# A change to a kernel

A Trainium2 kernel in raw Bass. Each change is traced through the code before it is run; then its result is given, and at the end why.

## The inputs

From the reference program:

~~~python
kernel_name = 'mk_adj_seq_d2_adj_512_8e23d1'
~~~

The reference program's inputs, by name, type and shape:

~~~text
x: float32 [128, 128, 512]
adj: float32 [128, 128, 128]
L0_gnn_W_q: float32 [512, 512]
L0_gnn_b_q: float32 [512]
L0_gnn_W_k: float32 [512, 512]
L0_gnn_b_k: float32 [512]
L0_gnn_W_v: float32 [512, 512]
L0_gnn_b_v: float32 [512]
L0_gnn_w_g: float32 [1024]
L0_gnn_b_g: float32 []
L1_gnn_Wq: float32 [512, 512]
L1_gnn_bq: float32 [512]
L1_gnn_Wk: float32 [512, 512]
L1_gnn_bk: float32 [512]
L1_gnn_Wc: float32 [512, 512]
L1_gnn_gamma: float32 [512]
L1_gnn_beta: float32 [512]
~~~

## The kernel

This version passes the check below. Parts that the changes do not touch are left out, as marked.

~~~python
from collections import namedtuple
from contextlib import ExitStack
import concourse.bass as bass
from concourse import mybir
P = 128
GRAPHS = 128
D = 512
HEADS = 8
HD = D // HEADS
C = D // P
GG = 4
NG = GRAPHS // GG
COLS = GG * P
# ... lines 14 to 18 left out
SCALE0 = float(HD) ** -0.5
SCALE1 = float(D) ** -0.5
BIG = 3.0e38
Iteration = namedtuple("Iteration", "t u p par l0 l1 second nxt")
def gnn_program(nc, xT, x, adj, wq, wk, wv, wqT1, wkT1, wc, bq0, bk0, bv0, wg, bg, bq1, bk1,
# ... lines 24 to 31 left out
    with ExitStack() as ctx:
        def sb(name, shape, dt=f32):
            return ctx.enter_context(nc.sbuf_tensor(name, shape, dt))
        def sem(name):
            return ctx.enter_context(nc.semaphore(name))
        w_hi = {n: sb(f"w{n}_hi", [P, C, D], f32r) for n in "qkvmc"}
        w_lo = {n: sb(f"w{n}_lo", [P, C, D], f32r) for n in "qkvmc"}
        xT_land = [sb(f"xT_land{i}", [P, C, COLS]) for i in range(2)]
        x_hi = sb("x_hi", [P, C, COLS], f32r)
        x_lo = sb("x_lo", [P, C, COLS], f32r)
        q_hi = sb("q_hi", [P, COLS], f32r)
        q_lo = sb("q_lo", [P, COLS], f32r)
# ... lines 44 to 48 left out
        x1T = sb("x1T", [P, C, COLS])
# ... lines 50 to 54 left out
        x1n = sb("x1n", [P, GG, D])
        xn = [sb(f"xn{i}", [P, D]) for i in range(2)]
        adj_sb = [sb(f"adj_sb{i}", [P, GG, P]) for i in range(2)]
        ln_adj = sb("ln_adj", [P, GG, P])
        bias0 = sb("bias0", [P, GG, P])
        mask = sb("mask", [P, GG, P], bf16)
        att1 = sb("att1", [P, GG, P])
        att1T_hi = sb("att1T_hi", [P, GG, P], f32r)
        att1T_lo = sb("att1T_lo", [P, GG, P], f32r)
        scratch = sb("scratch", [P, D])
# ... lines 65 to 70 left out
        ident = sb("ident", [P, P])
        cols = sb("cols", [P, 4 * C])
        bq0_c, bk0_c, bq1_c, bk1_c = (cols[:, C * i:C * (i + 1)] for i in range(4))
        consts = sb("consts", [P, 16])
        bg_c, nbg_c, r0_c, half_c, eps_c, eps1_c, minus_c = (consts[:, i:i + 1] for i in range(7))
        u1_c = consts[:, 8:8 + C]
        nbq0_c = consts[:, 12:12 + C]
        carrier = sb("carrier", [P, 2 * C + GG])
        a_c = sb("a_c", [P, GG])
        c_c = sb("c_c", [P, GG])
        r_c = sb("r_c", [P, GG])
        nmax = sb("nmax", [P, PAIR])
        sums = sb("sums", [P, PAIR])
        rcp = sb("rcp", [P, PAIR])
        stats1 = sb("stats1", [P, 3 * GG])
        nmax1, sums1, rcp1 = (stats1[:, GG * i:GG * (i + 1)] for i in range(3))
# ... lines 87 to 93 stand in the diff
                   dve_q=4, dve_k=4, dve_b=1, dve_max=2 * C, dve_rcp=2 * C, dve_v=4, dve_pv=4,
                   dve_x1=4, dve_a=4, dve_r=4, dve_mask=1, dve_sa=1, dve_sub=1, dve_max1=1,
                   dve_rcp1=1, dve_att1=1, dve_tp=1, dve_y=4, dve_res=4, dve_bn=4, dve_mean=4,
                   dve_x=4, act_x=4, pool_p=2 * C, pool_eps=4, pool_rstd=4, pool_nmr=4,
                   pool_gam=4, pool_out=4)
        s = {n: sem(n) for n in PER}
        s_xT = [sem(f"xT_loaded{i}") for i in range(2)]
        s_adj = [sem(f"adj_loaded{i}") for i in range(2)]
        s_xn = [sem(f"xn_loaded{i}") for i in range(2)]
        s_out = [sem(f"out_stored{i}") for i in range(GG)]
        s_wld = {n: sem(f"w{n}_loaded") for n in ("q", "k", "v", "q1", "k1", "c")}
        s_const = sem("const_loaded")
        s_zero = sem("pool_zeroed")
# ... lines 107 to 124 stand in the diff
            return [(w_hi[n][:, d, :], w_lo[n][:, d, :]) for d in range(C)]
        def act_cols(hi, lo):
            return [(hi[:, d, :], lo[:, d, :]) for d in range(C)]
# ... lines 128 to 131 left out
        def iterations(eng, body):
            def step(p, par, **kinds):
                t = 2 * p + par
                body(Iteration(**{**dict(t=t, u=t - 1, p=p, par=par, l0=True, l1=True, second=False,
                                         nxt=True), **kinds}))
            step(0, 0, l1=False)
            step(0, 1, second=True)
            with eng.Fori(1, NG // 2 - 1) as p:
                step(p, 0)
                step(p, 1)
            step(NG // 2 - 1, 0)
            step(NG // 2 - 1, 1, nxt=False)
            step(NG // 2, 0, l0=False, nxt=False)
        block = ctx.enter_context(nc.Block())
        @block.sync
        def _(sp):
            def load_xT(t, par):
                sp.dma_start(flat(xT_land[par]), xT[bass.ds(t * P, P), :]).then_inc(s_xT[par], 16)
            def load_adj(t, par):
# ... lines 151 to 159 stand in the diff
            sp.dma_start(v_sb[:, :, :], wk).then_inc(s_wld["k"], 16)
            load_xT(0, 0)
            for i in range(2):
                sp.dma_start(flat(probsT[i]), wv[:, 2 * i:2 * i + 2, :].rearrange("p a b -> p (a b)"))\
                  .then_inc(s_wld["v"], 16)
            sp.dma_start(bq0_c, bq0).then_inc(s_const, 16)
            sp.dma_start(bk0_c, bk0).then_inc(s_const, 16)
            sp.dma_start(bg_c, bg.to_broadcast([P, 1])).then_inc(s_const, 16)
            sp.dma_start(wg1_b[:, :], wg[:, 0:D].to_broadcast([P, D])).then_inc(s_const, 16)
            sp.dma_start(wg2_b[:, :], wg[:, D:2 * D].to_broadcast([P, D])).then_inc(s_const, 16)
            sp.dma_start(bv_b[:, :], bv0.to_broadcast([P, D])).then_inc(s_const, 16)
            sp.dma_start(gamma_b[:, :], gamma.to_broadcast([P, D])).then_inc(s_const, 16)
            sp.dma_start(beta_b[:, :], beta.to_broadcast([P, D])).then_inc(s_const, 16)
            load_adj(0, 0)
            load_xn(0, 0)
            load_xn(0, 1)
            sp.wait_ge(s["dve_a"], nth("dve_a", 0, 0))
# ... lines 177 to 183 stand in the diff
                if it.nxt:
                    if it.l1:
                        sp.wait_ge(s["dve_pv"], nth("dve_pv", u, 3))
                    else:
                        sp.wait_ge(s_wlo, 1)
                    load_xT(t + 1, 1 - it.par)
                    for g in range(2):
                        sp.wait_ge(s["dve_a"], nth("dve_a", t, g + 2))
                        load_xn(t + 1, g)
                    if it.l1:
                        sp.wait_ge(s["dve_mask"], nth("dve_mask", u))
                    load_adj(t + 1, 1 - it.par)
# ... lines 196 to 211 stand in the diff
        @block.tensor
# ... lines 213 to 223 stand in the diff
            for f in range(C):
                mm = nc.tensor.matmul(bank[5][:, 0:1], bk1_c[:, f:f + 1].to_broadcast([P, P]),
                                      bq1_c[:, f:f + 1], start=(f == 0), stop=(f == C - 1))
            for d in range(C):
                for f in range(C):
# ... lines 229 to 244 stand in the diff
                if g < 2 and second:
                    pe.wait_ge(s["dve_v"], nth("dve_v", t - 1, g + 2))
                if g >= 2:
                    pe.wait_ge(s["dve_v"], nth("dve_v", t, g - 2))
                hi_lo(bank[2 + g % 2][:, :], act_rows(x_hi, x_lo, g), w_rows("v")).then_inc(s["pe_v"], 1)
            def scores(t, c):
                pe.wait_ge(s["dve_q"], nth("dve_q", t, c))
                pe.wait_ge(s["dve_k"], nth("dve_k", t, c))
                for g in range(GG):
# ... lines 254 to 260 left out
                    mm = hi_lo(bank[4 + g // 2][:, (g % 2) * 2 * P:(g % 2 + 1) * 2 * P],
                               [(q_hi[:, cols_g], q_lo[:, cols_g])], [(k_hi[:, g, :], k_lo[:, g, :])])
                    if g % 2:
                        mm.then_inc(s["pe_s"], 1)
            def turn(t, c):
                for h in range(2):
                    pe.wait_ge(s["pool_p"], nth("pool_p", t, 2 * c + h))
                    for k in range(HALF):
                        mm = nc.tensor.transpose(bank[6 + h][:, k * P:(k + 1) * P],
                                                 probs[:, h * HALF + k, :], ident[:, :])
                    mm.then_inc(s["pe_t"], 1)
            def pv(t, c, b):
                for h in range(2):
                    pe.wait_ge(s["act_pt"], nth("act_pt", t, 2 * c + h))
                    if c == 0 and h == 0:
                        pe.wait_ge(s["dve_v"], nth("dve_v", t, GG - 1))
                    for g in range(2 * h, 2 * h + 2):
                        for e in range(2):
                            mm = nc.tensor.matmul(bank[b][e * HD:(e + 1) * HD, g * P:(g + 1) * P],
                                                  v_sb[:, g, c * P + e * HD:c * P + (e + 1) * HD],
                                                  probsT[c % 2][:, 2 * g + e, :], start=True, stop=True)
                mm.then_inc(s["pe_pv"], 1)
            def body(it):
# ... lines 284 to 301 stand in the diff
                    pe.wait_ge(s["act_pt"], nth("act_pt", u, 5))
                    turn(u, 3)
                if not last:
                    v(t, 1, first, second)
                if not first:
                    pv(u, 3, 6)
                if not last:
# ... lines 309 to 317 stand in the diff
                            pe.wait_ge(s["dve_v"], nth("dve_v", t, c + 2))
                        else:
                            pe.wait_ge(s["dve_res"], nth("dve_res", u - 1, c + 2))
                        if c == 0:
                            pe.wait_ge(s["dve_x1"], nth("dve_x1", u, 3))
                            if second:
                                pe.wait_ge(s_wlo, 8)
                    else:
                        pe.wait_ge(s["act_g"], nth("act_g", u, c - 2))
                    hi_lo(bank[2 + c % 2][:, :], w_cols("m", c), act_cols(x1_hi, x1_lo)).then_inc(s["pe_g"], 1)
                def xw(g):
                    if g == 0:
                        if not last:
                            pe.wait_ge(s["dve_k"], nth("dve_k", t, 1))
                        else:
                            pe.wait_ge(s["dve_k"], nth("dve_k", u, 3))
                    else:
                        pe.wait_ge(s["act_x1n"], nth("act_x1n", u, g - 1))
                    for d in range(C):
                        mm = nc.tensor.transpose(bank[1][:, d * P:(d + 1) * P],
                                                 x1T[:, d, g * P:(g + 1) * P], ident[:, :])
                    mm.then_inc(s["pe_x"], 1)
                def sa(c):
                    if c == 0:
                        if not last:
                            pe.wait_ge(s["dve_q"], nth("dve_q", t, 1))
                        else:
                            pe.wait_ge(s["dve_q"], nth("dve_q", u, 3))
                    pe.wait_ge(s["act_g"], nth("act_g", u, c))
                    for g in range(GG):
                        cols_g = slice(g * P, (g + 1) * P)
                        mm = nc.tensor.matmul(bank[0][:, cols_g], g_sb[c % 2][:, cols_g], x1T[:, c, cols_g],
                                              start=(c == 0 and g == 0), stop=(c == C - 1),
                                              skip_group_check=True)
                    if c == C - 1:
                        mm.then_inc(s["pe_sa"], 1)
                def yw(g):
# ... lines 355 to 358 left out
                    hi_lo(bank[2 + g % 2][:, :], act_rows(x1_hi, x1_lo, g), w_rows("c")).then_inc(s["pe_y"], 1)
                def cx(g, b):
                    pe.wait_ge(s["dve_y"], nth("dve_y", u, g))
                    hi_lo(bank[b][:, :], [(att1T_hi[:, g, :], att1T_lo[:, g, :])],
                          [(y_hi[g % 2][:, :], y_lo[g % 2][:, :])]).then_inc(s["pe_ctx"], 1)
                if not first:
# ... lines 365 to 368 left out
                if not last:
                    if not first:
# ... lines 371 to 373 left out
                if not first:
# ... lines 375 to 381 left out
                if not last:
                    scores(t, 1)
                if not first:
                    sa(3)
# ... lines 386 to 398 stand in the diff
                    else:
                        pe.wait_ge(s["dve_max"], nth("dve_max", u, 7))
                    pe.wait_ge(s["dve_att1"], nth("dve_att1", u))
                    for g in range(GG):
# ... lines 403 to 408 stand in the diff
                    pe.wait_ge(s["dve_tp"], nth("dve_tp", u))
                    if not last:
                        pe.wait_ge(s["dve_q"], nth("dve_q", t, 2))
# ... lines 412 to 414 left out
                    if not last:
                        pe.wait_ge(s["dve_k"], nth("dve_k", t, 2))
                    else:
                        pe.wait_ge(s["act_x1n"], nth("act_x1n", u, 3))
# ... lines 419 to 421 left out
                if not last:
                    pe.wait_ge(s["act_pt"], nth("act_pt", t, 2))
                    pv(t, 0, 6)
                    if not first:
                        pe.wait_ge(s["dve_tp"], nth("dve_tp", u))
# ... lines 427 to 438 stand in the diff
                    pe.wait_ge(s["dve_pv"], nth("dve_pv", t, 0))
                    pe.wait_ge(s["dve_pv"], nth("dve_pv", t, 1))
                    turn(t, 2)
                if not first:
                    cx(3, 3)
                if not last:
# ... lines 445 to 448 left out
        def _(act):
            act.wait_ge(s_wld["q"], 16)
            nc.scalar.activation(w_hi["q"][:, :, :], xT_land[1][:, :, :], ACT.Copy, scale=-SCALE0)\
# ... lines 452 to 465 stand in the diff
            def log_adj(t, loads, par):
                act.wait_ge(s_adj[par], 16 * loads)
# ... lines 468 to 490 stand in the diff
                    for k in range(h * HALF, (h + 1) * HALF):
                        op = nc.scalar.activation(probs[:, k, :], probs[:, k, :], ACT.Exp,
                                                  bias=nmax[:, k:k + 1], scale=-1.0,
                                                  accum_out=sums[:, k:k + 1])
                    op.then_inc(s["act_exp"], 1)
            def turned(t, c):
                for h in range(2):
                    act.wait_ge(s["pe_t"], nth("pe_t", t, 2 * c + h))
                    nc.scalar.activation(probsT[c % 2][:, h * HALF:(h + 1) * HALF, :]
                                         .rearrange("p a b -> p (a b)"),
                                         bank[6 + h][:, :], ACT.Copy).then_inc(s["act_pt"], 1)
            def x1hi(t, c):
                act.wait_ge(s["dve_pv"], nth("dve_pv", t, c))
                nc.scalar.activation(x1_hi[:, c, :], x1T[:, c, :], ACT.Copy).then_inc(s["act_x1"], 1)
            def body(it):
                t, u = it.t, it.u
                def g_out(c):
                    act.wait_ge(s["pe_g"], nth("pe_g", u, c))
                    nc.scalar.activation(g_sb[c % 2][:, :], bank[2 + c % 2][:, :], ACT.Identity,
                                         bias=u1_c[:, c:c + 1]).then_inc(s["act_g"], 1)
                def x1_out(g):
                    act.wait_ge(s["pe_x"], nth("pe_x", u, g))
                    if not it.second:
                        act.wait_ge(s_out[g], 16 * u)
                    nc.scalar.activation(x1n[:, g, :], bank[1][:, :], ACT.Copy).then_inc(s["act_x1n"], 1)
                def y_out(g):
                    act.wait_ge(s["pe_y"], nth("pe_y", u, g))
                    nc.scalar.activation(y_hi[g % 2][:, :], bank[2 + g % 2][:, :], ACT.Copy)\
                      .then_inc(s["act_y"], 1)
                def norm(g):
                    act.wait_ge(s["pool_nmr"], nth("pool_nmr", u, g))
# ... lines 522 to 534 stand in the diff
                    g_out(1)
                    x1_out(1)
                if it.l0:
                    turned(t, 0)
                if it.l1:
# ... lines 540 to 543 left out
                if it.l0:
                    exps(t, 1)
                if it.l1:
                    act.wait_ge(s["dve_max1"], nth("dve_max1", u))
                    for g in range(GG):
                        op = nc.scalar.activation(att1[:, g, :], att1[:, g, :], ACT.Exp,
                                                  bias=nmax1[:, g:g + 1], scale=-1.0,
                                                  accum_out=sums1[:, g:g + 1])
                    op.then_inc(s["act_exp1"], 1)
# ... lines 553 to 563 stand in the diff
                    norm(0)
                    y_out(3)
                    norm(1)
                if not it.l1:
                    act.wait_ge(s_wld["c"], 16)
                    nc.scalar.activation(w_hi["c"][:, :, :], x1T[:, :, :], ACT.Copy).then_inc(s_whi, 1)
                if it.l0:
# ... lines 571 to 592 stand in the diff
            nc.vector.memset(eps_c, EPS_ADJ)
# ... lines 594 to 602 stand in the diff
                                           op1=ALU.subtract).then_inc(s_wlo, 1)
# ... lines 604 to 609 stand in the diff
                op = nc.vector.tensor_tensor(w_lo["v"][:, half, :].rearrange("p a b -> p (a b)"),
                                             flat(probsT[i]),
                                             w_hi["v"][:, half, :].rearrange("p a b -> p (a b)").bitcast(f32),
                                             ALU.subtract)
# ... lines 614 to 622 stand in the diff
            dve.wait_ge(s_cst, 1)
            dve.wait_ge(s_zero, 1)
# ... lines 625 to 635 stand in the diff
                    op = nc.vector.scalar_tensor_tensor(
                        out=k_lo[r, :, e * P:(e + 1) * P],
# ... lines 638 to 643 stand in the diff
                  .then_inc(s["dve_v"], 1)
            def bias(t):
                dve.wait_ge(s["pe_cb"], nth("pe_cb", t))
                dve.wait_ge(s["act_ln"], nth("act_ln", t))
                for g in range(GG):
                    op = nc.vector.scalar_tensor_tensor(out=bias0[:, g, :], in0=bank[5][:, g * P:(g + 1) * P],
                                                        scalar=a_c[:, g:g + 1], in1=ln_adj[:, g, :],
                                                        op0=ALU.add, op1=ALU.subtract)
                op.then_inc(s["dve_b"], 1)
            def maxima(t, c):
                for h in range(2):
                    if c == 0 and h == 0:
                        dve.wait_ge(s["dve_b"], nth("dve_b", t))
                    carry_wait(s["pe_s"], nth("pe_s", t, 2 * c + h), 2 * c + h)
                    for k in range(h * HALF, (h + 1) * HALF):
                        op = nc.vector.tensor_tensor_reduce(
                            out=probs[:, k, :], in0=bank[4 + h][:, (k % HALF) * P:(k % HALF + 1) * P],
                            in1=bias0[:, k // 2, :], scale=1.0, scalar=BIG, op0=ALU.add, op1=ALU.min,
                            accum_out=nmax[:, k:k + 1])
                    op.then_inc(s["dve_max"], 1)
# ... lines 664 to 668 left out
            def residual0(t, c, b, par):
                dve.wait_ge(s["pe_pv"], nth("pe_pv", t, c))
                nc.vector.tensor_tensor(x1T[:, c, :], bank[b][:, :], xT_land[par][:, c, :], ALU.add)\
                  .then_inc(s["dve_pv"], 1)
            def x1lo(t, c):
# ... lines 674 to 688 stand in the diff
                                                   scale=-1.0, scalar=nbg_c, op0=ALU.mult, op1=ALU.add,
                                                   accum_out=a_c[:, g:g + 1])
# ... lines 691 to 707 stand in the diff
                def masked_scores():
                    par_u = 1 - it.par
                    dve.wait_ge(s["dve_r"], nth("dve_r", u, 3))
                    nc.vector.tensor_scalar(flat(mask), flat(adj_sb[par_u]), 0.0, None, ALU.not_equal)
                    nc.vector.tensor_scalar(scratch[:, :], flat(adj_sb[par_u]), 0.0, MASKED, ALU.is_equal,
                                            ALU.mult).then_inc(s["dve_mask"], 1)
                    dve.wait_ge(s["dve_mask"], nth("dve_mask", u))
                    dve.wait_ge(s["pe_sa"], nth("pe_sa", u))
                    for g in range(GG):
                        op = nc.vector.scalar_tensor_tensor(out=att1[:, g, :],
                                                            in0=bank[0][:, g * P:(g + 1) * P],
                                                            scalar=r_c[:, g:g + 1], in1=mask[:, g, :],
                                                            op0=ALU.add, op1=ALU.mult)
                    op.then_inc(s["dve_sa"], 1)
                    dve.wait_ge(s["dve_sa"], nth("dve_sa", u))
                    nc.vector.tensor_tensor(flat(att1), flat(att1), scratch[:, :], ALU.add)\
# ... lines 724 to 726 left out
                def attention1():
                    dve.wait_ge(s["act_exp1"], nth("act_exp1", u))
                    nc.vector.reciprocal(rcp1, sums1).then_inc(s["dve_rcp1"], 1)
                    dve.wait_ge(s["dve_rcp1"], nth("dve_rcp1", u))
                    for g in range(GG):
                        op = nc.vector.scalar_tensor_tensor(out=att1[:, g, :], in0=att1[:, g, :],
                                                            scalar=rcp1[:, g:g + 1], in1=mask[:, g, :],
                                                            op0=ALU.mult, op1=ALU.mult)
                    op.then_inc(s["dve_att1"], 1)
                def att1T_low():
                    dve.wait_ge(s["act_tp"], nth("act_tp", u))
                    nc.vector.tensor_tensor(flat(att1T_lo), bank[5][:, :], flat(att1T_hi).bitcast(f32),
                                            ALU.subtract).then_inc(s["dve_tp"], 1)
                def y_low(g):
                    dve.wait_ge(s["act_y"], nth("act_y", u, g))
                    nc.vector.tensor_tensor(y_lo[g % 2][:, :], bank[2 + g % 2][:, :],
                                            y_hi[g % 2][:, :].bitcast(f32), ALU.subtract)\
                      .then_inc(s["dve_y"], 1)
                def residual1(g, b):
                    dve.wait_ge(s["pe_ctx"], nth("pe_ctx", u, g))
                    nc.vector.tensor_tensor(x1n[:, g, :], bank[b][:, :], x1n[:, g, :], ALU.add)\
                      .then_inc(s["dve_res"], 1)
                    dve.wait_ge(s["dve_res"], nth("dve_res", u, g))
                    nc.vector.bn_stats(bnst[:, :], x1n[:, g, :]).then_inc(s["dve_bn"], 1)
# ... lines 751 to 757 stand in the diff
                if it.l0:
                    v_out(t, 0)
                    v_out(t, 1)
                if it.l1:
                    x1lo(u, 3)
                if it.l0:
                    maxima(t, 0)
# ... lines 765 to 771 stand in the diff
                if it.l0:
                    maxima(t, 1)
                if it.l1:
                    masked_scores()
# ... lines 776 to 791 stand in the diff
                    nc.vector.tensor_tensor(flat(w_lo["c"]), flat(x1T), flat(w_hi["c"]).bitcast(f32),
                                            ALU.subtract).then_inc(s_wlo, 1)
                    dve.wait_ge(s_wlo, 8)
                if it.l0:
                    residual0(t, 0, 6, it.par)
                    maxima(t, 2)
                    residual0(t, 1, 7, it.par)
# ... lines 799 to 816 stand in the diff
        @block.gpsimd
        def _(pool):
# ... lines 819 to 821 left out
            def probabilities(t, c):
                for h in range(2):
                    half = slice(h * HALF, (h + 1) * HALF)
                    pool.wait_ge(s["dve_rcp"], nth("dve_rcp", t, 2 * c + h))
                    nc.gpsimd.tensor_tensor(probs[:, half, :], probs[:, half, :],
                                            rcp[:, half].unsqueeze(2).to_broadcast([P, HALF, P]), ALU.mult)\
                        .then_inc(s["pool_p"], 1)
            def body(it):
                t, u = it.t, it.u
                def sigma(g):
                    pool.wait_ge(s["dve_mean"], nth("dve_mean", u, g))
                    nc.gpsimd.tensor_tensor(lnst[:, g, 0:1], lnst[:, g, 0:1], minus_c, ALU.mult)
                    nc.gpsimd.tensor_tensor(lnst[:, g, 3:4], lnst[:, g, 1:2], eps1_c, ALU.add)\
# ... lines 835 to 839 left out
                    nc.gpsimd.tensor_tensor(lnst[:, g, 3:4], lnst[:, g, 0:1], lnst[:, g, 2:3], ALU.mult)\
                        .then_inc(s["pool_nmr"], 1)
                def affine(g):
                    pool.wait_ge(s["act_nrm"], nth("act_nrm", u, g))
                    nc.gpsimd.tensor_tensor(x1n[:, g, :], x1n[:, g, :], gamma_b[:, :], ALU.mult)\
                        .then_inc(s["pool_gam"], 1)
                    pool.wait_ge(s["pool_gam"], nth("pool_gam", u, g))
                    nc.gpsimd.tensor_tensor(x1n[:, g, :], x1n[:, g, :], beta_b[:, :], ALU.add)\
# ... lines 848 to 899 left out
~~~

## The check

Each version is built for the chip and then run in the instruction-level simulator with its race detector on. The run must end, and the outputs must be finite and agree with the reference within bounds. A version can fail by a data race, a semaphore race, a deadlock, NaN or inf, wrong values, a read of memory that it has not written, or a refusal by the build. The simulator fills memory that was never written with NaN and refuses most reads of bytes that still belong to an earlier tile.

## Change 1, to the kernel above

~~~diff
--- before.py
+++ after.py
@@ -87,7 +87,7 @@
         bnst = sb("bnst", [P, 6])
         lnst = sb("lnst", [P, GG, 4])
         bank = [ctx.enter_context(nc.psum_tensor(f"bank{i}", [P, 512], f32)) for i in range(8)]
-        PER = dict(pe_qk=8, pe_cb=1, pe_s=8, pe_t=8, pe_v=4, pe_pv=4, pe_g=4, pe_x=4, pe_sa=1,
+        PER = dict(pe_q=4, pe_k=4, pe_cb=1, pe_s=8, pe_t=8, pe_v=4, pe_pv=4, pe_g=4, pe_x=4, pe_sa=1,
                    pe_y=4, pe_tp=1, pe_ctx=4,
                    act_q=4, act_k=4, act_exp=2 * C, act_pt=2 * C, act_x1=4, act_g=4, act_x1n=4,
                    act_y=4, act_ln=1, act_exp1=1, act_tp=1, act_nrm=4,
@@ -107,18 +107,20 @@
         s_whi = sem("act_w_hi")
         s_wlo = sem("dve_w_lo")
         s_m = sem("pe_m")
+        m_banks = (2, 3, 6, 7)
+        s_const1 = sem("const1_loaded")
         s_cst = sem("dve_const")
         s_half = sem("dve_half")
         def nth(name, t, k=0):
             return t * PER[name] + k + 1
         def hi_lo(out_ap, st, mv):
-            n = len(st)
-            for i in range(n):
-                (sh, sl), (mh, ml) = st[i], mv[i]
-                nc.tensor.matmul(out_ap, sh, mh, start=(i == 0), stop=False)
-                nc.tensor.matmul(out_ap, sh, ml, start=False, stop=False)
-                last = nc.tensor.matmul(out_ap, sl, mh, start=False, stop=(i == n - 1))
+            for i in range(len(st)):
+                last = hi_lo_part(out_ap, st[i], mv[i], i == 0, i == len(st) - 1)
             return last
+        def hi_lo_part(out_ap, st, mv, start, stop):
+            nc.tensor.matmul(out_ap, st[0], mv[0], start=start, stop=False)
+            nc.tensor.matmul(out_ap, st[0], mv[1], start=False, stop=False)
+            return nc.tensor.matmul(out_ap, st[1], mv[0], start=False, stop=stop)
         def w_cols(n, c):
             return [(w_hi[n][:, d, c * P:(c + 1) * P], w_lo[n][:, d, c * P:(c + 1) * P]) for d in range(C)]
         def w_rows(n):
@@ -151,9 +153,9 @@
                 sp.dma_start(adj_sb[par][:, :, :], adj_v[:, bass.ds(t * GG, GG), :]).then_inc(s_adj[par], 16)
             def load_xn(t, g):
                 sp.dma_start(xn[g % 2][:, :], x[bass.ds(t * COLS + g * P, P), :]).then_inc(s_xn[g % 2], 16)
-            sp.dma_start(ident[:, :], ident_in).then_inc(s_const, 16)
-            sp.dma_start(bq1_c, bq1).then_inc(s_const, 16)
-            sp.dma_start(bk1_c, bk1).then_inc(s_const, 16)
+            sp.dma_start(ident[:, :], ident_in).then_inc(s_const1, 16)
+            sp.dma_start(bq1_c, bq1).then_inc(s_const1, 16)
+            sp.dma_start(bk1_c, bk1).then_inc(s_const1, 16)
             sp.dma_start(x1T[:, :, :], wqT1).then_inc(s_wld["q1"], 16)
             sp.dma_start(x1n[:, :, :], wkT1).then_inc(s_wld["k1"], 16)
             sp.dma_start(xT_land[1][:, :, :], wq).then_inc(s_wld["q"], 16)
@@ -177,7 +179,7 @@
             load_xn(0, 2)
             sp.wait_ge(s["dve_a"], nth("dve_a", 0, 1))
             load_xn(0, 3)
-            sp.wait_ge(s_m, 1)
+            sp.wait_ge(s_m, C + 1)
             sp.dma_start(x1T[:, :, :], wc).then_inc(s_wld["c"], 16)
             def body(it):
                 t, u = it.t, it.u
@@ -196,16 +198,13 @@
                 def store(g):
                     sp.wait_ge(s["pool_out"], nth("pool_out", u, g))
                     sp.dma_start(out[bass.ds(u * COLS + g * P, P), :], x1n[:, g, :]).then_inc(s_out[g], 16)
-                if it.l1:
-                    store(0)
-                    store(1)
                 if it.nxt:
                     for g in range(2, 4):
                         sp.wait_ge(s["dve_a"], nth("dve_a", t + 1, g - 2))
                         load_xn(t + 1, g)
                 if it.l1:
-                    store(2)
-                    store(3)
+                    for g in range(GG):
+                        store(g)
             iterations(sp, body)
             for g in range(GG):
                 sp.wait_ge(s_out[g], 16 * NG)
@@ -213,11 +212,12 @@
         def _(pe):
             pe.wait_ge(s_wld["q1"], 16)
             pe.wait_ge(s_wld["k1"], 16)
-            pe.wait_ge(s_const, 16 * 11)
+            pe.wait_ge(s_const1, 16 * 3)
             for d in range(C):
                 for f in range(C):
-                    mm = nc.tensor.matmul(bank[d][:, :], x1T[:, f, d * P:(d + 1) * P], x1n[:, f, :],
+                    mm = nc.tensor.matmul(bank[m_banks[d]][:, :], x1T[:, f, d * P:(d + 1) * P], x1n[:, f, :],
                                           start=(f == 0), stop=(f == C - 1))
+                mm.then_inc(s_m, 1)
             for f in range(C):
                 mm = nc.tensor.matmul(bank[4][:, :], bk1_c[:, f:f + 1].to_broadcast([P, P]), x1T[:, f, :],
                                       start=(f == 0), stop=(f == C - 1))
@@ -229,16 +229,14 @@
                     mm = nc.tensor.matmul(bank[5][:, 1 + d:2 + d], x1n[:, f, d * P:(d + 1) * P],
                                           bq1_c[:, f:f + 1], start=(f == 0), stop=(f == C - 1))
             mm.then_inc(s_m, 1)
-            def qk(t, c, first):
-                if c == 0:
-                    if first:
-                        pe.wait_ge(s_wlo, 7)
-                        pe.wait_ge(s["dve_x"], nth("dve_x", t, C - 1))
-                    else:
-                        pe.wait_ge(s["dve_x"], nth("dve_x", t, C - 1))
-                        pe.wait_ge(s["dve_q"], nth("dve_q", t - 1, 3))
-                hi_lo(bank[0][:, :], w_cols("q", c), act_cols(x_hi, x_lo)).then_inc(s["pe_qk"], 1)
-                hi_lo(bank[1][:, :], w_cols("k", c), act_cols(x_hi, x_lo)).then_inc(s["pe_qk"], 1)
+            def project_k(t, c):
+                for d in range(C):
+                    if c == 0:
+                        pe.wait_ge(s["dve_x"], nth("dve_x", t, d))
+                    mm = hi_lo_part(bank[1][:, :], w_cols("k", c)[d], act_cols(x_hi, x_lo)[d], d == 0, d == C - 1)
+                mm.then_inc(s["pe_k"], 1)
+            def project_q(t, c):
+                hi_lo(bank[0][:, :], w_cols("q", c), act_cols(x_hi, x_lo)).then_inc(s["pe_q"], 1)
             def v(t, g, first, second):
                 if g < 2 and not first and not second:
                     pe.wait_ge(s["dve_res"], nth("dve_res", t - 2, g + 2))
@@ -284,18 +282,25 @@
                 t, u = it.t, it.u
                 first, second, last = not it.l1, it.second, not it.l0
                 if not last:
-                    qk(t, 0, first)
+                    if first:
+                        pe.wait_ge(s_wlo, 2)
+                    else:
+                        pe.wait_ge(s["dve_k"], nth("dve_k", t - 1, 3))
+                    project_k(t, 0)
+                    if not first:
+                        pe.wait_ge(s["dve_q"], nth("dve_q", t - 1, 3))
+                    project_q(t, 0)
                     if not first:
                         pe.wait_ge(s["dve_max"], nth("dve_max", t - 1, 2 * C - 1))
                     else:
-                        pe.wait_ge(s["dve_a"], nth("dve_a", t, 3))
                         pe.wait_ge(s_cst, 1)
-                    if not first:
-                        pe.wait_ge(s["dve_a"], nth("dve_a", t, 3))
+                    pe.wait_ge(s["dve_a"], nth("dve_a", t, 3))
                     for g in range(GG):
                         mm = nc.tensor.transpose(bank[5][:, g * P:(g + 1) * P],
                                                  c_c[:, g:g + 1].to_broadcast([P, P]), ident[:, :])
                     mm.then_inc(s["pe_cb"], 1)
+                    if first:
+                        pe.wait_ge(s_wlo, 7)
                     v(t, 0, first, second)
                 if not first:
                     pe.wait_ge(s["dve_pv"], nth("dve_pv", u, 2))
@@ -309,9 +314,8 @@
                     scores(t, 0)
                     v(t, 2, first, second)
                     v(t, 3, first, second)
-                    pe.wait_ge(s["dve_q"], nth("dve_q", t, 0))
-                    pe.wait_ge(s["dve_k"], nth("dve_k", t, 0))
-                    qk(t, 1, first)
+                    project_k(t, 1)
+                    project_q(t, 1)
                 def gw(c):
                     if c < 2:
                         if not last:
@@ -386,13 +390,11 @@
                     yw(0)
                     yw(1)
                 if not last:
-                    if first:
-                        pe.wait_ge(s["dve_q"], nth("dve_q", t, 1))
-                    else:
+                    if not first:
+                        pe.wait_ge(s["act_x1n"], nth("act_x1n", u, 3))
+                    project_k(t, 2)
+                    if not first:
                         pe.wait_ge(s["dve_sa"], nth("dve_sa", u))
-                        pe.wait_ge(s["act_x1n"], nth("act_x1n", u, 3))
-                    pe.wait_ge(s["dve_k"], nth("dve_k", t, 1))
-                    qk(t, 2, first)
                 if not first:
                     if not last:
                         pe.wait_ge(s["dve_max"], nth("dve_max", t, 3))
@@ -403,6 +405,7 @@
                         mm = nc.tensor.transpose(bank[5][:, g * P:(g + 1) * P], att1[:, g, :], ident[:, :])
                     mm.then_inc(s["pe_tp"], 1)
                 if not last:
+                    project_q(t, 2)
                     pe.wait_ge(s["act_pt"], nth("act_pt", t, 1))
                     turn(t, 1)
                 if not first:
@@ -427,12 +430,10 @@
                     scores(t, 2)
                     pe.wait_ge(s["act_pt"], nth("act_pt", t, 3))
                     pv(t, 1, 7)
-                    pe.wait_ge(s["dve_q"], nth("dve_q", t, 2))
-                    pe.wait_ge(s["dve_k"], nth("dve_k", t, 2))
                     if not first:
-                        pe.wait_ge(s["dve_res"], nth("dve_res", u, 0))
                         pe.wait_ge(s["dve_res"], nth("dve_res", u, 1))
-                    qk(t, 3, first)
+                    project_k(t, 3)
+                    project_q(t, 3)
                 if not first:
                     cx(2, 2)
                 if not last:
@@ -452,14 +453,19 @@
               .then_inc(s_whi, 1)
             act.wait_ge(s_wld["k"], 16)
             nc.scalar.activation(w_hi["k"][:, :, :], v_sb[:, :, :], ACT.Copy).then_inc(s_whi, 1)
+            def x_hi_chunk(par, c):
+                nc.scalar.activation(x_hi[:, c, :], xT_land[par][:, c, :], ACT.Copy).then_inc(s["act_x"], 1)
+            act.wait_ge(s_xT[0], 16)
+            for c in range(C):
+                x_hi_chunk(0, c)
             act.wait_ge(s_wld["v"], 32)
             for i in range(2):
                 op = nc.scalar.activation(w_hi["v"][:, 2 * i:2 * i + 2, :].rearrange("p a b -> p (a b)"),
                                           flat(probsT[i]), ACT.Copy)
             op.then_inc(s_whi, 1)
-            act.wait_ge(s_m, 1)
             for d in range(C):
-                nc.scalar.activation(w_hi["m"][:, d, :], bank[d][:, :], ACT.Copy, scale=-SCALE1)\
+                act.wait_ge(s_m, d + 1)
+                nc.scalar.activation(w_hi["m"][:, d, :], bank[m_banks[d]][:, :], ACT.Copy, scale=-SCALE1)\
                   .then_inc(s_whi, 1)
             act.wait_ge(s_cst, 1)
             act.wait_ge(s_zero, 1)
@@ -468,23 +474,18 @@
                 nc.scalar.activation(ln_adj[:, :, :], adj_sb[par][:, :, :], ACT.Ln,
                                      bias=eps_c).then_inc(s["act_ln"], 1)
             log_adj(0, 1, 0)
-            def x_hi_part(t, loads, par):
-                act.wait_ge(s_xT[par], 16 * loads)
-                for c in range(C):
-                    nc.scalar.activation(x_hi[:, c, :], xT_land[par][:, c, :], ACT.Copy)\
-                      .then_inc(s["act_x"], 1)
-            x_hi_part(0, 1, 0)
-            def qk_hi(t, c):
-                act.wait_ge(s["pe_qk"], nth("pe_qk", t, 2 * c))
-                nc.scalar.activation(q_hi[:, :], bank[0][:, :], ACT.Identity,
-                                     bias=nbq0_c[:, c:c + 1]).then_inc(s["act_q"], 1)
-                act.wait_ge(s["pe_qk"], nth("pe_qk", t, 2 * c + 1))
+            def k_high(t, c):
+                act.wait_ge(s["pe_k"], nth("pe_k", t, c))
                 for e in range(2):
                     r = slice(e * HD, (e + 1) * HD)
                     op = nc.scalar.activation(k_hi[r, :, e * P:(e + 1) * P],
                                               bank[1][r, :].rearrange("p (g j) -> p g j", g=GG),
                                               ACT.Identity, bias=bk0_c[r, c:c + 1])
                 op.then_inc(s["act_k"], 1)
+            def q_high(t, c):
+                act.wait_ge(s["pe_q"], nth("pe_q", t, c))
+                nc.scalar.activation(q_hi[:, :], bank[0][:, :], ACT.Identity,
+                                     bias=nbq0_c[:, c:c + 1]).then_inc(s["act_q"], 1)
             def exps(t, c):
                 for h in range(2):
                     act.wait_ge(s["dve_max"], nth("dve_max", t, 2 * c + h))
@@ -522,13 +523,15 @@
                     nc.scalar.activation(x1n[:, g, :], x1n[:, g, :], ACT.Identity,
                                          bias=lnst[:, g, 3:4], scale=lnst[:, g, 2:3]).then_inc(s["act_nrm"], 1)
                 if it.l0:
-                    qk_hi(t, 0)
+                    k_high(t, 0)
+                    q_high(t, 0)
                 if it.l1:
                     turned(u, 3)
                     x1hi(u, 3)
                 if it.l0:
                     exps(t, 0)
-                    qk_hi(t, 1)
+                    k_high(t, 1)
+                    q_high(t, 1)
                 if it.l1:
                     g_out(0)
                     x1_out(0)
@@ -553,11 +556,12 @@
                     y_out(0)
                     y_out(1)
                 if it.l0:
-                    qk_hi(t, 2)
+                    k_high(t, 2)
                 if it.l1:
                     act.wait_ge(s["pe_tp"], nth("pe_tp", u))
                     nc.scalar.activation(flat(att1T_hi), bank[5][:, :], ACT.Copy).then_inc(s["act_tp"], 1)
                 if it.l0:
+                    q_high(t, 2)
                     turned(t, 1)
                 if it.l1:
                     y_out(2)
@@ -571,22 +575,27 @@
                     x1hi(t, 0)
                     exps(t, 2)
                     x1hi(t, 1)
-                    qk_hi(t, 3)
+                    k_high(t, 3)
+                    q_high(t, 3)
                 if it.nxt:
-                    act.wait_ge(s["pe_qk"], nth("pe_qk", t, 2 * C - 1))
-                    x_hi_part(t + 1, it.p + 1 + it.par, 1 - it.par)
+                    act.wait_ge(s["pe_q"], nth("pe_q", t, C - 1))
+                    act.wait_ge(s_xT[1 - it.par], 16 * (it.p + 1 + it.par))
+                    x_hi_chunk(1 - it.par, 0)
+                    x_hi_chunk(1 - it.par, 1)
+                if it.l0:
+                    turned(t, 2)
+                if it.nxt:
+                    x_hi_chunk(1 - it.par, 2)
+                    x_hi_chunk(1 - it.par, 3)
+                if it.l0:
+                    exps(t, 3)
+                    x1hi(t, 2)
                 if it.l1:
                     norm(2)
-                if it.l0:
-                    turned(t, 2)
-                if it.l1:
                     norm(3)
                 if it.nxt:
                     act.wait_ge(s["dve_b"], nth("dve_b", t))
                     log_adj(t + 1, it.p + 1 + it.par, 1 - it.par)
-                if it.l0:
-                    exps(t, 3)
-                    x1hi(t, 2)
             iterations(act, body)
         @block.vector
         def _(dve):
@@ -594,9 +603,6 @@
             nc.vector.memset(eps1_c, EPS_LN)
             nc.vector.memset(minus_c, -1.0)
             nc.vector.memset(half_c, -0.5).then_inc(s_half, 1)
-            dve.wait_ge(s_const, 16 * 11)
-            nc.vector.tensor_scalar(nbq0_c, bq0_c, -SCALE0, None, ALU.mult)
-            nc.vector.tensor_scalar(nbg_c, bg_c, -1.0, None, ALU.mult)
             dve.wait_ge(s_whi, 1)
             nc.vector.scalar_tensor_tensor(out=flat(w_lo["q"]), in0=flat(xT_land[1]), scalar=-SCALE0,
                                            in1=flat(w_hi["q"]).bitcast(f32), op0=ALU.mult,
@@ -604,6 +610,15 @@
             dve.wait_ge(s_whi, 2)
             nc.vector.tensor_tensor(flat(w_lo["k"]), flat(v_sb), flat(w_hi["k"]).bitcast(f32),
                                     ALU.subtract).then_inc(s_wlo, 1)
+            def x_low_chunk(t, par, c):
+                dve.wait_ge(s["act_x"], nth("act_x", t, c))
+                nc.vector.tensor_tensor(x_lo[:, c, :], xT_land[par][:, c, :], x_hi[:, c, :].bitcast(f32),
+                                        ALU.subtract).then_inc(s["dve_x"], 1)
+            for c in range(C):
+                x_low_chunk(0, 0, c)
+            dve.wait_ge(s_const, 16 * 8)
+            nc.vector.tensor_scalar(nbq0_c, bq0_c, -SCALE0, None, ALU.mult)
+            nc.vector.tensor_scalar(nbg_c, bg_c, -1.0, None, ALU.mult)
             dve.wait_ge(s_whi, 3)
             for i in range(2):
                 half = slice(2 * i, 2 * i + 2)
@@ -614,9 +629,11 @@
             op.then_inc(s_wlo, 1)
             for d in range(C):
                 dve.wait_ge(s_whi, 4 + d)
-                nc.vector.scalar_tensor_tensor(out=w_lo["m"][:, d, :], in0=bank[d][:, :], scalar=-SCALE1,
+                nc.vector.scalar_tensor_tensor(out=w_lo["m"][:, d, :], in0=bank[m_banks[d]][:, :],
+                                               scalar=-SCALE1,
                                                in1=w_hi["m"][:, d, :].bitcast(f32), op0=ALU.mult,
                                                op1=ALU.subtract).then_inc(s_wlo, 1)
+            dve.wait_ge(s_m, C + 1)
             nc.vector.tensor_scalar(v1_b[:, :], bank[4][:, :], -SCALE1, None, ALU.mult)
             nc.vector.tensor_scalar(r0_c, bank[5][:, 0:1], -SCALE1, None, ALU.mult)
             nc.vector.tensor_scalar(u1_c, bank[5][:, 1:1 + C], -SCALE1, None, ALU.mult).then_inc(s_cst, 1)
@@ -625,11 +642,7 @@
             def carry_wait(semaphore, value, word):
                 dve.wait_ge(semaphore, value)
                 nc.vector.memset(carrier[0:1, word:word + 1], 0.0)
-            def qk_lo(t, c):
-                dve.wait_ge(s["act_q"], nth("act_q", t, c))
-                nc.vector.scalar_tensor_tensor(out=q_lo[:, :], in0=bank[0][:, :], scalar=nbq0_c[:, c:c + 1],
-                                               in1=q_hi[:, :].bitcast(f32), op0=ALU.add,
-                                               op1=ALU.subtract).then_inc(s["dve_q"], 1)
+            def k_low(t, c):
                 dve.wait_ge(s["act_k"], nth("act_k", t, c))
                 for e in range(2):
                     r = slice(e * HD, (e + 1) * HD)
@@ -638,6 +651,11 @@
                         in0=bank[1][r, :].rearrange("p (g j) -> p g j", g=GG), scalar=bk0_c[r, c:c + 1],
                         in1=k_hi[r, :, e * P:(e + 1) * P].bitcast(f32), op0=ALU.add, op1=ALU.subtract)
                 op.then_inc(s["dve_k"], 1)
+            def q_low(t, c):
+                dve.wait_ge(s["act_q"], nth("act_q", t, c))
+                nc.vector.scalar_tensor_tensor(out=q_lo[:, :], in0=bank[0][:, :], scalar=nbq0_c[:, c:c + 1],
+                                               in1=q_hi[:, :].bitcast(f32), op0=ALU.add,
+                                               op1=ALU.subtract).then_inc(s["dve_q"], 1)
             def v_out(t, g):
                 dve.wait_ge(s["pe_v"], nth("pe_v", t, g))
                 nc.vector.tensor_tensor(v_sb[:, g, :], bank[2 + g % 2][:, :], bv_b[:, :], ALU.add)\
@@ -674,15 +692,9 @@
                 dve.wait_ge(s["act_x1"], nth("act_x1", t, c))
                 nc.vector.tensor_tensor(x1_lo[:, c, :], x1T[:, c, :], x1_hi[:, c, :].bitcast(f32),
                                         ALU.subtract).then_inc(s["dve_x1"], 1)
-            def x_lo_part(t, par):
-                for c in range(C):
-                    dve.wait_ge(s["act_x"], nth("act_x", t, c))
-                    nc.vector.tensor_tensor(x_lo[:, c, :], xT_land[par][:, c, :],
-                                            x_hi[:, c, :].bitcast(f32), ALU.subtract)\
-                      .then_inc(s["dve_x"], 1)
-            def gates(t, loads):
-                for g in range(GG):
-                    dve.wait_ge(s_xn[g % 2], 16 * (loads + g // 2))
+            def gates(t, graphs):
+                for g in graphs:
+                    dve.wait_ge(s_xn[g % 2], 16 * (2 * t + 1 + g // 2))
                     if g > 0:
                         dve.wait_ge(s["dve_a"], nth("dve_a", t, g - 1))
                     nc.vector.tensor_tensor_reduce(out=scratch[:, :], in0=xn[g % 2][:, :], in1=wg1_b[:, :],
@@ -691,17 +703,17 @@
                     nc.vector.tensor_tensor_reduce(out=xn[g % 2][:, :], in0=xn[g % 2][:, :], in1=wg2_b[:, :],
                                                    scale=-1.0, scalar=0.0, op0=ALU.mult, op1=ALU.add,
                                                    accum_out=c_c[:, g:g + 1]).then_inc(s["dve_a"], 1)
-            gates(0, 1)
-            dve.wait_ge(s_xT[0], 16)
-            x_lo_part(0, 0)
+            gates(0, range(GG))
             def body(it):
                 t, u = it.t, it.u
                 def row_terms(g):
                     dve.wait_ge(s["act_x1n"], nth("act_x1n", u, g))
                     if g > 0:
                         dve.wait_ge(s["dve_r"], nth("dve_r", u, g - 1))
+                    elif it.nxt:
+                        dve.wait_ge(s["dve_a"], nth("dve_a", t + 1, 1))
                     else:
-                        dve.wait_ge(s["dve_a"], nth("dve_a", t if it.l0 else u, 3))
+                        dve.wait_ge(s["dve_a"], nth("dve_a", NG - 1, 3))
                     nc.vector.tensor_tensor_reduce(out=scratch[:, :], in0=x1n[:, g, :], in1=v1_b[:, :],
                                                    scale=1.0, scalar=r0_c, op0=ALU.mult, op1=ALU.add,
                                                    accum_out=r_c[:, g:g + 1]).then_inc(s["dve_r"], 1)
@@ -751,7 +763,8 @@
                     carry_wait(s["dve_bn"], nth("dve_bn", u, g), 2 * C + g)
                     nc.vector.bn_aggr(lnst[:, g, 0:2], bnst[:, :]).then_inc(s["dve_mean"], 1)
                 if it.l0:
-                    qk_lo(t, 0)
+                    k_low(t, 0)
+                    q_low(t, 0)
                     bias(t)
                 if it.l1:
                     residual0(u, 3, 6, 1 - it.par)
@@ -765,7 +778,11 @@
                     v_out(t, 2)
                     v_out(t, 3)
                     recips(t, 0)
-                    qk_lo(t, 1)
+                    k_low(t, 1)
+                    q_low(t, 1)
+                if it.nxt:
+                    dve.wait_ge(s["dve_a"], nth("dve_a", t, 3))
+                    gates(t + 1, (0, 1))
                 if it.l1:
                     for g in range(GG):
                         row_terms(g)
@@ -776,16 +793,24 @@
                 if it.l0:
                     recips(t, 1)
                 if it.l1:
+                    attention1()
                     y_low(0)
-                    attention1()
                     y_low(1)
                 if it.l0:
-                    qk_lo(t, 2)
+                    k_low(t, 2)
                 if it.l1:
                     att1T_low()
+                if it.l0:
+                    q_low(t, 2)
+                if it.nxt:
+                    gates(t + 1, (2,))
+                if it.l1:
                     residual1(0, 0)
                     residual1(1, 1)
                     y_low(2)
+                if it.nxt:
+                    gates(t + 1, (3,))
+                if it.l1:
                     y_low(3)
                 if not it.l1:
                     dve.wait_ge(s_whi, 8)
@@ -799,18 +824,18 @@
                     x1lo(t, 0)
                     x1lo(t, 1)
                     recips(t, 2)
-                    qk_lo(t, 3)
+                    k_low(t, 3)
+                    q_low(t, 3)
                 if it.nxt:
-                    dve.wait_ge(s_xT[1 - it.par], 16 * (it.p + 1 + it.par))
-                    x_lo_part(t + 1, 1 - it.par)
+                    for c in range(C):
+                        x_low_chunk(t + 1, 1 - it.par, c)
+                if it.l0:
+                    maxima(t, 3)
+                    residual0(t, 2, 6, it.par)
                 if it.l1:
                     residual1(2, 2)
                     residual1(3, 3)
-                if it.nxt:
-                    gates(t + 1, 2 * t + 3)
-                if it.l0:
-                    maxima(t, 3)
-                    residual0(t, 2, 6, it.par)
+                if it.l0:
                     recips(t, 3)
                     x1lo(t, 2)
             iterations(dve, body)
~~~

### Trace

1. Hunks in order.
 - PER: `pe_qk=8` becomes `pe_q=4`, `pe_k=4`.
 - Setup names: `m_banks = (2, 3, 6, 7)`, `s_const1`, and `hi_lo` split through `hi_lo_part`.
 - SP: three loads move to `s_const1`; the wait on `s_m` becomes `C + 1`; all stores come after the xn loads.
 - PE setup: `s_const1` 48, m products in banks 2, 3, 6, 7, one `s_m` increment each.
 - PE: `qk` becomes `project_k` (bank 1) and `project_q` (bank 0), with moved waits in four places.
 - ACT: x_hi chunks move early, `k_high`/`q_high` are split, norm(2), norm(3) and `log_adj` come later.
 - DVE: x_lo chunks and const work move, m reads use `m_banks`, `k_low`/`q_low` are split, gates for t+1 are split (0,1), (2), (3) through the body, `attention1` precedes `y_low(0)`, and maxima(t,3) precedes residual1(2).

2. Constant counts. `s_const` keeps bq0, bk0, bg, wg1, wg2, bv, gamma, beta: eight loads, and DVE waits `16 * 8`. `s_const1` gets ident, bq1, bk1: 48. Both waits are full sums, which is what the Trainium skill's DMA page asks before data counts as landed. ACT needs bk0_c and nbq0_c; it passes `act.wait_ge(s_cst, 1)` first, and DVE raises s_cst after its s_const wait.

3. `s_m`: four increments in the d loop plus one final gives 5. SP overwrites x1T only after 5, when the bank 4 and bank 5 products have finished reading. ACT reads bank m_banks[d] after d+1; PE matmuls complete in program order. DVE reads banks 4 and 5 after `dve.wait_ge(s_m, C + 1)`. `s_whi` stays q1 k2 v3 m4..7 c8, and `s_wlo` likewise.

4. Are the m banks reused too early? project_k(0,0) and project_q(0,0) write banks 1 and 0, which setup no longer uses. Bank 2 is first reused by v(0,0), after `pe.wait_ge(s_wlo, 7)`, which follows every DVE read and, through s_whi, every ACT read. Banks 6 and 7 follow later on the same queue. Bank 5's transposes wait s_cst. project_k(0,0) waits s_wlo 2 (both low weights) and dve_x(0,d), so weights and x chunks exist.

5. Bank 1 over a middle trip t, u=t-1. k(t,0): waits dve_k(t-1,3), which implies the ACT read by act_k. k(t,1): its explicit waits are gone, but scores(t,0) stands just before with `pe.wait_ge(s["dve_k"], nth("dve_k", t, c))`. xw(0) waits dve_k(t,1). k(t,2) waits act_x1n(u,3), after the last ACT read of the transposes. cx(1,1) follows a wait on dve_k(t,2). k(t,3) waits dve_res(u,1), the read of cx(1). When first, scores(t,1) and scores(t,2) supply dve_k.

6. Bank 0: q(t,0) waits dve_q(t-1,3); q(t,1) follows scores(t,0); sa(0) waits dve_q(t,1); q(t,2) follows the dve_sa wait; cx(0) follows dve_q(t,2). For q(t,3), is the dropped dve_res(u,0) needed? dve_res increments come from one engine in order, with a wait on each inside residual1, so reaching (u,1) includes (u,0).

7. q_hi, q_lo, k_hi, k_lo overwritten under scores? k_high(t,c) waits pe_k(t,c), raised by a matmul issued after scores(t,c-1); for c=0 after scores(t-1,3). TensorE completion is in program order. q is the same through pe_q; the low halves follow act_k and act_q.

8. x_hi overwrite: chunks for t+1 wait pe_q(t,3), the last PE reader of x_hi and x_lo in the trip, all v and k products being earlier. x_lo follows act_x. xT counts: t=0 waits 16 on buffer 1, t=1 waits 32 on buffer 0; both match the loads issued.

9. Gates moved earlier. Does gates(t+1,·) overwrite a_c or c_c still in use? bias(t) at the head of the body has waited pe_cb(t) and read a_c already. xn semaphore: `16 * (2 * t + 1 + g // 2)` with t+1=1 gives 48, 48, 64, 64; buffer 0 has loads (0,0),(0,2),(1,0),(1,2): 48 then 64. Each next load waits the consuming dve_a.

10. scratch: gates(0,1) opens with dve_a(t,3); row_terms(0) waits dve_a(t+1,1); masked_scores waits dve_r(u,3) and then dve_mask; gates(2) waits dve_a(t+1,1) and writes after the att1 addition on the in-order queue. At t=NG-1 nxt is false and the wait uses dve_a(NG-1,3); t=NG uses the same value. Both have been reached.

11. SP against DVE: body t runs dve_pv(u,3), then xn(t+1,0..1) on dve_a(t,2..3), then dve_mask(u), adj, then xn 2, 3 on dve_a(t+1,0..1), then stores. DVE gives residual0(u,3), gates(0,1), masked_scores, gates(2), gates(3) in the same order. No cycle. Stores of t-2 at the end of SP body t-1 hang on ACT norm(3) in body t-1, which nothing in DVE body t blocks. x1_out(g) waits `16 * u`, still the right count.

12. Middle of the body: PE yw, k(2), dve_sa, dve_att1, transposes, q(2), turn(1). ACT: exp1, y_out(0), y_out(1), k_high(2), act_tp, q_high(2), turned(1). DVE: attention1, y_low(0,1), k_low(2), att1T_low, q_low(2). Each waits only on earlier entries of the others.

13. Tail: DVE x_low chunks 2 and 3 now hang on turned(t,2), so on turn(t,2) and pool_p(t,4..5), fed by recips(t,2), which is earlier. PE reaches turn(2) after cx(2,2), whose dve_y(u,2) is done; cx(3,3) needs dve_y(u,3), also done. maxima(t,3) and residual0(t,2) then precede residual1(2). One condition is hidden: residual1(2) now waits indirectly on probabilities(t,2), so Pool must not run sigma(2) ahead of it. The Pool order is left out; recips(t,2) preceded residual1(2) before, so no fault is shown.

14. probs and nmax: maxima(t,3) waits pe_s behind scores(t,3), whose lines are left out, and the printed PE order places turn(t,2) before that region. Late log_adj still waits dve_b(t); bias(t+1) in the next body is its reader. norm(2) and norm(3) only need pool_nmr.

15. Weighing: every removed wait is replaced by one in scores or by an in-order count. The riskiest new access is project_k(t,2) into bank 1 with no dve_k wait beside it, closed by `pe.wait_ge(s["act_x1n"], nth("act_x1n", u, 3))` and by the dve_k wait in scores(t,1). The remaining doubt is the hidden Pool order, where a deadlock would be the failure. The forecast is that the version passes.

Verdict before the run: it passes the check (chance of passing: 83 in 100).

### Result

The version passed the check.

## Why change 1 passed

A near version failed with a data race:

~~~text
RaceCondition: Single-core race (core 0)
WRITE(scratch) without proper synchronization with prior op WRITE(scratch) which is DVE instruction #26, but this WRITE is only synchronized with DVE instructions through #25.
Prior Instruction I-4389 : DVE TENSOR_TENSOR_REDUCE wait:S[dve_a]>=1 out=[dt.float32@scratch_set:[[512, 128], [1, 512]], dt.float32@a_c_set+1:[[4, 128], [1, 1]]] in=[dt.float32@xn1_set:[[512, 128], [1, 512]], dt.float32@wg1_b_set:[[512, 128], [1, 512]], dt.float32@consts_set+1:[[16, 128], [1, 1]], -1] isa_opcode=174 verify=True op_name=TENSOR_TENSOR_REDUCE rd1_en=True subdim=0 shape=CustomDveShape.TTSS imm2=0.0 row=1 perf_max=0 stateful=False 
[cut]
~~~

From that version to this one:

~~~diff
--- before.py
+++ after.py
@@ -696,5 +696,5 @@
                 for g in graphs:
                     dve.wait_ge(s_xn[g % 2], 16 * (2 * t + 1 + g // 2))
-                    if g in (1, 3):
+                    if g > 0:
                         dve.wait_ge(s["dve_a"], nth("dve_a", t, g - 1))
                     nc.vector.tensor_tensor_reduce(out=scratch[:, :], in0=xn[g % 2][:, :], in1=wg1_b[:, :],
@@ -711,6 +711,8 @@
                     if g > 0:
                         dve.wait_ge(s["dve_r"], nth("dve_r", u, g - 1))
+                    elif it.nxt:
+                        dve.wait_ge(s["dve_a"], nth("dve_a", t + 1, 1))
                     else:
-                        dve.wait_ge(s["dve_a"], nth("dve_a", t if it.l0 else u, 3))
+                        dve.wait_ge(s["dve_a"], nth("dve_a", NG - 1, 3))
                     nc.vector.tensor_tensor_reduce(out=scratch[:, :], in0=x1n[:, g, :], in1=v1_b[:, :],
                                                    scale=1.0, scalar=r0_c, op0=ALU.mult, op1=ALU.add,
@@ -780,4 +782,5 @@
                     q_low(t, 1)
                 if it.nxt:
+                    dve.wait_ge(s["dve_a"], nth("dve_a", t, 3))
                     gates(t + 1, (0, 1))
                 if it.l1:
~~~

The place most easily broken is `scratch`, which `gates`, `row_terms` and `masked_scores` all write on DVE, now interleaved. The rule behind the message: one DVE write following another into the same bytes needs a wait or an explicit drain, and queue order does not count.

In `gates` the line is `if g > 0:` with `dve.wait_ge(s["dve_a"], nth("dve_a", t, g - 1))`. The near version had `if g in (1, 3):`. Its message names a prior write with `wait:S[dve_a]>=1`, `xn1` and `a_c_set+1`, which is `gates(0, ...)` at g=1. The later write is unnamed; likely it is g=2, which there waits only for its xn load. That load follows `nth("dve_a", 0, 0)`, so g=0 is covered and g=1 is not, which fits "only synchronized with DVE instructions through #25".

Here g=2 waits dve_a >= 2. Two further lines guard the new neighbours: `nth("dve_a", t, 3)` before `gates(t + 1, (0, 1))`, and `nth("dve_a", t + 1, 1)` in `row_terms(0)`. Dropping either alone is not run.

The Trainium skill reports that a DVE read-after-write without a semaphore is unsafe on trn2; it does not settle this write-after-write.

The trace in hindsight. The forecast was right. Step 10 decided it with "gates(2) waits dve_a(t+1,1)". Its clause "writes after the att1 addition on the in-order queue" gives no completion order: `attention1()` runs between them and waits `act_exp1`, and ACT raises that only after `dve_max1`, whose increment is left out.

Step 15, "every removed wait is replaced by one in scores or by an in-order count", is false: the dve_x wait became one per chunk in `project_k`, and `s_wlo` 7 moved before `v`.

Steps 13 and 14 rest on left-out lines (Pool order, the region of scores(t,3)). The pass shows no deadlock in the simulator, which settles the Pool doubt there.

To carry over. When work on a shared scratch buffer is split and interleaved on DVE, check for each write that a semaphore wait covers the previous access to that buffer; the engine's queue order alone was refused by the race detector.
